# A change to a kernel

A Trainium2 kernel in raw Bass. Each change is traced through the code before it is run; then its result is given, and at the end why.

## The inputs

From the reference program:

~~~python
kernel_name = 'mk_gnn_preln_d2_gnn_r32_c346f4'
~~~

The reference program's inputs, by name, type and shape:

~~~text
x: float32 [3125, 128]
src: int32 [100000]
dst: int32 [100000]
edge_type_5: int32 [100000]
L0_gnn_Wq: float32 [128, 128]
L0_gnn_Wk: float32 [128, 128]
L0_gnn_Wv: float32 [128, 128]
L0_gnn_Wo: float32 [128, 128]
L0_gnn_bo: float32 [128]
L0_gnn_ln1_g: float32 [128]
L0_gnn_ln1_b: float32 [128]
L0_gnn_W1: float32 [128, 256]
L0_gnn_b1: float32 [256]
L0_gnn_W2: float32 [256, 128]
L0_gnn_b2: float32 [128]
L0_gnn_ln2_g: float32 [128]
L0_gnn_ln2_b: float32 [128]
L1_gnn_W_Q: float32 [5, 8, 128, 16]
L1_gnn_W_K: float32 [5, 8, 128, 16]
L1_gnn_W_V: float32 [5, 8, 128, 16]
L1_gnn_attn_bias: float32 [5, 8]
L1_gnn_out_proj_w: float32 [128, 128]
L1_gnn_out_proj_b: float32 [128]
L1_gnn_ln_gamma: float32 [128]
L1_gnn_ln_beta: float32 [128]
~~~

## The kernel

This version passes the check below. Parts that the changes do not touch are left out, as marked.

~~~python
from contextlib import ExitStack
import numpy as np
import concourse.bass as bass
from concourse import mybir
ALU = mybir.AluOpType
ACT = mybir.ActivationFunctionType
AX_X = mybir.AxisListType.X
PE = mybir.EngineType.PE
F32, BF16, F16, I32 = mybir.dt.float32, mybir.dt.bfloat16, mybir.dt.float16, mybir.dt.int32
P = 128
N = 3125
E = 100000
D = 128
H = 8
DH = D // H
R = 5
# ... lines 17 to 22 left out
NG = NB * SUBS
assert NB * NODES == N and GROUP * R <= P
NPAD = NB * P
# ... lines 26 to 32 left out
class Pass:
    def __init__(self, size, count, unit):
        self.size, self.count = size, count
        self.steps = -(-(T + count - 1) // (G * unit)) * unit
        self.items = self.steps * G
        self.cols = -(-(self.items + TURN) // P)
L0 = Pass(NODES, NB, 1)
L1 = Pass(GROUP, NG, RING)
GW = 2 * G
GWP = GW * P
WIDE_STEPS = L1.items // GW
CHUNK = NB // 5
BUFS = 4
# ... lines 46 to 65 left out
def over_blocks(eng, body, ring=2):
    assert NB % ring == 1
    for b in range(2 * ring):
        body(b, b % ring, b < 2)
    with eng.Fori(2, NB // ring) as i:
        for k in range(ring):
            body(i * ring + k, k, False)
    body(NB - 1, 0, False)
# ... lines 74 to 76 left out
def scalar_onehots(act, net, out, away, values, m, first, away_ready, made):
    if there(m - 1):
        act.wait_ge(made, m)
    for i in range(SHARE):
        last = act.activation(away[:, i, :], net.lane[:, :], ACT.Abs, bias=values[:, cols(first + i, 1)],
# ... lines 82 to 89 left out
def cols(start, size):
    return bass.ds(start, size)
# ... lines 92 to 95 left out
def build(nc, a, out):
    with ExitStack() as ctx:
        net = Net()
        net.nc, net.a, net.out = nc, a, out
        def sb(name, shape, dt):
            return ctx.enter_context(nc.sbuf_tensor(name, shape, dt))
# ... lines 102 to 141 left out
        with nc.sbuf_tensor("raw", [P, JT, KW, P], I32) as raw:
# ... lines 143 to 145 left out
        with nc.sbuf_tensor("q0", [P, NB * 3 * D], BF16) as q0:
            run(nodes0, q0)
            run(edges0, q0)
        run(nodes1)
        with nc.sbuf_tensor("q1", [P, NG * 3 * D], BF16) as q1:
            run(logits1, q1)
        with nc.sbuf_tensor("probs", [P, L1.items * H], F32) as probs:
            with nc.sbuf_tensor("rsum", [P, NG * 3 * H], BF16) as rsum:
# ... lines 154 to 178 left out
def load_edges(net, raw):
# ... lines 180 to 182 left out
    rest = E - (full * P + rows) * P
    with ExitStack() as ctx:
# ... lines 185 to 196 left out
        def _(sp):
            sp.wait_ge(padded, 4)
            body = full * P * P
            for k, name in enumerate(("dst", "src", "edge_type_5")):
# ... lines 201 to 205 left out
                sp.dma_start(raw[rows:rows + 1, full, k, 0:rest],
                             v[E - rest:E].rearrange("(p e) -> p e", p=1)).then_inc(loaded, 16)
# ... lines 208 to 216 left out
            sp.dma_start(raw[rows:rows + 1, full, 3, 0:rest + 1],
                         v[E - rest - 1:E].rearrange("(p e) -> p e", p=1)).then_inc(loaded, 16)
# ... lines 219 to 236 left out
def sort_edges(net):
# ... lines 238 to 242 left out
    with ExitStack() as ctx:
        def sb(name, shape, dt):
            return ctx.enter_context(nc.sbuf_tensor(name, shape, dt))
# ... lines 246 to 255 left out
        before = sb("before", [P, 1], F32)
# ... lines 257 to 263 left out
        first = sb("first", [1, 1], I32)
        count = sb("count", [1, NPAD], F32)
# ... lines 266 to 268 left out
        def _(pool):
            unsorted = pool.value_load(net.flag[0:1, 0:1], min_val=0, max_val=1)
            with pool.If(unsorted > 0):
                pool.memset(below[:, :], 1.0).then_inc(blank, 1)
                pool.memset(count[:, :], 0.0).then_inc(blank, 1)
                pool.memset(first[:, :], -1).then_inc(blank, 1)
# ... lines 275 to 277 left out
                pool.dma_start(counters[0:NPAD, :].rearrange("n a -> a n"), count[:, :]).then_inc(cleared, 16)
                pool.dma_start(counters[NPAD:NPAD + P, :].rearrange("n a -> a n"), count[:, 0:P])\
                    .then_inc(cleared, 16)
                pool.dma_start(sorted_[3 * P:3 * P + 1, :], first[:, :]).then_inc(cleared, 16)
# ... lines 282 to 308 left out
                    sweep(t, False)
                pool.dma_start(count[:, :], counters[0:NPAD, :].rearrange("n a -> a n")).then_inc(whole, 16)
                pool.wait_ge(prefixed, 2)
                pool.dma_start(counters[0:NPAD, :].rearrange("n a -> a n"), prefix[:, :]).then_inc(whole, 16)
                pool.wait_ge(whole, 32)
                with pool.Fori(0, T) as t:
                    sweep(t, True)
                pool.dma_start(net.edges[0:T, :],
                               sorted_[0:T * words, :].rearrange("(t w) a -> t (w a)", w=words)).then_inc(final, 16)
                pool.wait_ge(final, 16)
        @block.vector
        def _(dve):
            unsorted = dve.value_load(net.flag[0:1, 0:1], min_val=0, max_val=1)
            with dve.If(unsorted > 0):
                dve.wait_ge(blank, 4)
                def sweep(t, moving):
                    done = t + T if moving else t
                    steps_before = t * STEP2 + T * STEP1 if moving else t * STEP1
                    count_ = [0]
                    def chain(ins):
                        count_[0] += 1
                        ins.then_inc(v_done, 1)
                        dve.wait_ge(v_done, steps_before + count_[0])
                    dve.wait_ge(fetched, (done + 1) * 32)
                    chain(dve.tensor_copy(colf[:, 0:3], col[:, 0:3]))
                    chain(dve.tensor_copy(rowf[:, :], row[:, :]))
                    chain(dve.tensor_scalar(eq[:, :], rowf[:, :], colf[:, 0:1], None, ALU.is_equal))
                    chain(dve.tensor_reduce(total[:, :], eq[:, :], AX_X, ALU.add))
                    chain(dve.tensor_tensor(eq[:, :], eq[:, :], below[:, :], ALU.mult))
                    chain(dve.tensor_reduce(before[:, :], eq[:, :], AX_X, ALU.add))
                    chain(dve.tensor_scalar(t1[:, :], before[:, :], 0.0, None, ALU.is_gt))
                    chain(dve.tensor_scalar(t2[:, :], net.part1[:, :], float(DUMP), None, ALU.add))
                    chain(dve.tensor_tensor(t2[:, :], t2[:, :], colf[:, 0:1], ALU.subtract))
                    chain(dve.tensor_tensor(t2[:, :], t2[:, :], t1[:, :], ALU.mult))
                    chain(dve.tensor_tensor(at[:, 0:1], t2[:, :], colf[:, 0:1], ALU.add))
                    dve.wait_ge(based, (done + 1) * 16)
                    chain(dve.tensor_tensor(new[:, :], base[:, :], total[:, :], ALU.add))
                    if moving:
                        for k in range(2):
                            chain(dve.scalar_tensor_tensor(out=t1[:, :], in0=base[:, :], scalar=float(k),
                                                           in1=before[:, :], op0=ALU.add, op1=ALU.add))
                            chain(dve.tensor_copy(wide[:, :], t1[:, :]))
                            chain(dve.tensor_scalar(wide[:, :], wide[:, :], 7, None, ALU.logical_shift_right))
                            chain(dve.tensor_copy(t2[:, :], wide[:, :]))
                            chain(dve.scalar_tensor_tensor(out=t1[:, :], in0=t2[:, :], scalar=3.0 * P,
                                                           in1=t1[:, :], op0=ALU.mult, op1=ALU.add))
                            if k == 0:
                                for j in range(3):
                                    chain(dve.tensor_scalar(at[:, 1 + j:2 + j], t1[:, :], float(j * P), None,
                                                            ALU.add))
                            else:
                                chain(dve.tensor_scalar(at[:, 4:5], t1[:, :], 3.0 * P, None, ALU.add))
                    n = 5 if moving else 1
                    dve.tensor_copy(at_i[:, 0:n], at[:, 0:n]).then_inc(computed, 1)
                    assert count_[0] == (STEP2 if moving else STEP1)
                STEP1, STEP2 = 12, 26
                with dve.Fori(0, T) as t:
                    sweep(t, False)
                dve.wait_ge(whole, 16)
                dve.tensor_tensor_scan(prefix[:, :], spread(net.ones[0:1, 0:1], [1, NPAD]), count[:, :], 0.0,
                                       ALU.mult, ALU.add).then_inc(prefixed, 1)
                dve.wait_ge(prefixed, 1)
                dve.tensor_tensor(prefix[:, :], prefix[:, :], count[:, :], ALU.subtract).then_inc(prefixed, 1)
                with dve.Fori(0, T) as t:
                    sweep(t, True)
def items(net, lay):
    with ExitStack() as ctx:
        programs = item_programs(net, lay, ctx)
        block = ctx.enter_context(net.nc.Block())
        @block.gpsimd
        def _(pool):
            programs.pool(pool)
        @block.sync
        def _(sp):
            programs.load(sp)
            programs.store(sp)
        @block.scalar
        def _(act):
            programs.floats(act)
        @block.vector
# ... lines 389 to 394 stand in the diff
            programs.turn(pe)
def item_programs(net, lay, ctx):
    nc = net.nc
    J = lay.cols
    one = lay is L1
    name = "l1" if one else "l0"
    def sb(what, shape, dt):
        return ctx.enter_context(nc.sbuf_tensor(f"{name}_{what}", shape, dt))
    (numbered, loaded, v_done, compared, counted, located, gathered, floats, rows_ready, stored, made, turned,
     copied, got_blocks) = sems(
        nc, name, "numbered", "loaded", "vector_done", "compared", "counted", "located", "gathered", "floats",
        "rows_ready", "stored", "made", "turned", "copied", "got_blocks")
    own = sb("own", [P, J, KW, P], I32)
    words = sb("words", [P, KW, J, P], F32)
    w1 = sb("w1", [P, J, P], F32)
    w2 = sb("w2", [P, J, P], F32)
    outs = [sb(f"out{n}", [P, J, P], F32) for n in range(4 if one else 2)]
    rows16 = sb("rows16", [P, J, P], F16)
    start16 = sb("start16", [P, J, P], BF16)
    before = sb("before", [P, JT, J * P], BF16)
    last_dst = sb("last_dst", [P, JT], I32)
    last = sb("last", [P, JT], F32)
    tiles = sb("tiles", [P, JT], F32)
    line = sb("line", [P, J * P], F32)
    number = sb("number", [P, J], F32)
    tile_of = sb("tile_of", [P, J], F32)
    which = sb("which", [P, 4, J], F32)
    which_i = sb("which_i", [P, 3, J], I32)
    tile_i = sb("tile_i", [P, J], I32)
    block_rows = nc.dram_tensor(f"{name}_block_rows", [3, J * P], I32).ap()
    firsts = (net.groups1, net.blocks1, net.sums1) if one else (net.blocks0,)
    ps = net.psum
    def pool_(pool):
        for tile, pattern, step in ((tiles, [[P, JT]], 1), (number, [[P, J]], 1), (line, [[1, J * P]], 0)):
            pool.iota(tile[:, :], pattern, base=0, channel_multiplier=step,
                      allow_small_or_imprecise_dtypes=True).then_inc(numbered, 1)
        pool.wait_ge(located, 1)
        for j in range(J):
            pool.indirect_dma_start(own[:, j, :, :].rearrange("p k e -> p (k e)"), None, net.edges,
                                    bass.IndirectOffsetOnAxis(ap=tile_i[:, j:j + 1], axis=0))\
                .then_inc(gathered, 16)
    def load(sp):
        with nc.allow_non_contiguous_dma(reason="one word for each tile"):
            sp.dma_start(last_dst[:, :], net.edges.rearrange("(j p) c -> p j c", p=P)[:, :, P - 1])\
                .then_inc(loaded, 16)
        sp.wait_ge(located, 2)
        with nc.allow_non_contiguous_dma(reason="one word for each item"):
            for k in range(len(firsts)):
                sp.dma_start(block_rows[k].rearrange("(j p) -> p j", p=P), which_i[:, k, :]).then_inc(stored, 16)
        sp.wait_ge(stored, 16 * len(firsts))
        for k, tile in enumerate(firsts):
            sp.dma_start(tile[:, :], block_rows[k:k + 1, :]).then_inc(got_blocks, 16)
    def store(sp):
        sp.wait_ge(rows_ready, 1)
        sp.dma_start((net.key_rows if one else net.local_rows).rearrange("(j p e) -> p j e", p=P, e=P),
                     rows16[:, :, :]).then_inc(stored, 16)
        if one:
            sp.wait_ge(rows_ready, 2)
            sp.dma_start(net.start_rows.rearrange("(j p e) -> p j e", p=P, e=P), start16[:, :, :])\
                .then_inc(stored, 16)
        sp.wait_ge(stored, 16 * (len(firsts) + (2 if one else 1)))
        sp.wait_ge(got_blocks, 16 * len(firsts))
    def floats_(act):
        act.wait_ge(gathered, 16 * J)
        for k in range(KW if one else 2):
            act.copy(words[:, k, :, :], own[:, :, k, :]).then_inc(floats, 1)
    done = [0]
    def chained(dve):
        def chain(ins):
            done[0] += 1
            ins.then_inc(v_done, 1)
            dve.wait_ge(v_done, done[0])
        def quotient(dst, src, size):
            chain(dve.tensor_scalar(dst, src, 0.5, 1.0 / size, ALU.add, ALU.mult))
            chain(dve.tensor_scalar(dst, dst, -0.5, ROUND, ALU.add, ALU.add))
            chain(dve.tensor_scalar(dst, dst, -ROUND, None, ALU.add))
        return chain, quotient
    def locate(dve):
        chain, quotient = chained(dve)
        dve.wait_ge(loaded, 16)
        dve.wait_ge(numbered, 3)
        chain(dve.tensor_copy(last[:, :], last_dst[:, :]))
        quotient(last[:, :], last[:, :], lay.size)
        chain(dve.tensor_scalar(last[:, :], last[:, :], float(lay.count - 1), None, ALU.min))
        chain(dve.tensor_tensor(last[:, :], last[:, :], tiles[:, :], ALU.add))
        for j in range(JT):
            dve.tensor_scalar(before[:, j, :], line[:, :], last[:, j:j + 1], None, ALU.is_gt)\
                .then_inc(compared, 1)
        dve.wait_ge(counted, 1)
        chain(dve.tensor_scalar(tile_of[:, :], ps[:, 0:J], float(TPAD - 1), None, ALU.min))
        dve.tensor_copy(tile_i[:, :], tile_of[:, :]).then_inc(located, 1)
        chain(dve.tensor_tensor(which[:, 0, :], number[:, :], tile_of[:, :], ALU.subtract))
        chain(dve.tensor_scalar(which[:, 0, :], which[:, 0, :], float(lay.count - 1), None, ALU.min))
        quotient(which[:, 1, :], which[:, 0, :], SUBS if one else 1)
        quotient(which[:, 3, :], which[:, 0, :], PER_BANK)
        chain(dve.tensor_scalar(which[:, 3, :], which[:, 3, :], float(BANK - PER_BANK * 3 * H), None, ALU.mult))
        chain(dve.scalar_tensor_tensor(out=which[:, 2, :], in0=which[:, 0, :], scalar=3.0 * H,
                                       in1=which[:, 3, :], op0=ALU.mult, op1=ALU.add))
        dve.tensor_copy(which_i[:, :, :], which[:, 0:3, :]).then_inc(located, 1)
        chain(dve.tensor_scalar(which[:, 3, :], which[:, 1, :], -float(NODES), None, ALU.mult))
        chain(dve.tensor_scalar(which[:, 0, :], which[:, 0, :], -float(lay.size), None, ALU.mult))
    def derive(dve):
        chain, quotient = chained(dve)
        def less(first):
            return spread(first.unsqueeze(2), [P, J, P])
        dst, src, rel, prev = (words[:, k, :, :] for k in range(KW))
        dve.wait_ge(floats, 1)
        if one:
            sub, outside = w1[:, :, :], w2[:, :, :]
            chain(dve.tensor_tensor(sub, dst, less(which[:, 0, :]), ALU.add))
            chain(dve.tensor_scalar(outside, sub, 0.0, OUTSIDE, ALU.is_lt, ALU.mult))
            chain(dve.tensor_scalar(outs[1][:, :, :], sub, float(GROUP - 1), OUTSIDE, ALU.is_gt, ALU.mult))
            chain(dve.tensor_tensor(outside, outside, outs[1][:, :, :], ALU.add))
            dve.wait_ge(floats, 3)
            chain(dve.tensor_tensor(outs[1][:, :, :], rel, outside, ALU.add))
            chain(dve.scalar_tensor_tensor(out=outs[2][:, :, :], in0=sub, scalar=float(R),
                                           in1=outs[1][:, :, :], op0=ALU.mult, op1=ALU.add))
            dve.tensor_copy(rows16[:, :, :], outs[2][:, :, :]).then_inc(rows_ready, 1)
            chain(dve.tensor_tensor(outside, outside, dst, ALU.add))
            chain(dve.tensor_tensor(outs[0][:, :, :], outside, less(which[:, 3, :]), ALU.add))
            dve.wait_ge(floats, 4)
            chain(dve.tensor_tensor(w1[:, :, :], dst, prev, ALU.is_equal))
            dve.tensor_scalar(start16[:, :, :], w1[:, :, :], -1.0, BIG, ALU.add, ALU.mult)\
                .then_inc(rows_ready, 1)
        else:
            chain(dve.tensor_tensor(outs[0][:, :, :], dst, less(which[:, 3, :]), ALU.add))
            dve.tensor_copy(rows16[:, :, :], outs[0][:, :, :]).then_inc(rows_ready, 1)
        dve.wait_ge(floats, 2)
        quotient(w2[:, :, :], src, NODES)
        row = w2 if one else outs[1]
        chain(dve.scalar_tensor_tensor(out=row[:, :, :], in0=w2[:, :, :], scalar=float(P - NODES), in1=src,
                                       op0=ALU.mult, op1=ALU.add))
        if one:
# ... lines 528 to 533 stand in the diff
            dve.tensor_copy(out[:, :], ps[:, base:base + J * P]).then_inc(copied, 1)
    def count(pe):
        pe.wait_ge(compared, JT)
        for c in range(J):
            for j in range(JT):
                mm = pe.matmul(ps[:, c:c + 1], before[:, j, c * P:(c + 1) * P], net.ones16[:, 0:1],
                               start=(j == 0), stop=(j == JT - 1))
        mm.then_inc(counted, 1)
    def turn(pe):
        pe.wait_ge(made, 1)
        for n, tile in enumerate(outs):
            if n >= 2:
                pe.wait_ge(copied, n - 1)
            for j in range(J):
# ... lines 548 to 558 stand in the diff
    dve.wait_ge(stats, NB * turn)
    st, mv, tmp = net.st, net.mv, net.tmp
    mean, var, half, both = mv[:, :, 0], mv[:, :, 1], tmp[:, 0, :], tmp[:, 1, :]
    steps = (
        lambda: dve.tensor_tensor(mean, st[:, :, 1], st[:, :, 4], ALU.add),
        lambda: dve.tensor_tensor(half, st[:, :, 1], st[:, :, 4], ALU.subtract),
        lambda: dve.tensor_tensor(both, st[:, :, 2], st[:, :, 5], ALU.add),
        lambda: dve.tensor_scalar(mean, mean, 0.5, None, ALU.mult),
        lambda: dve.tensor_tensor(half, half, half, ALU.mult),
        lambda: dve.tensor_scalar(both, both, 1.0 / D, None, ALU.mult),
        lambda: dve.scalar_tensor_tensor(out=var, in0=half, scalar=0.25, in1=both, op0=ALU.mult, op1=ALU.add),
    )
    for n, step in enumerate(steps):
        if n >= 3:
            dve.wait_ge(aggr, len(steps) * (turn - 1) + n - (0 if n == 6 else 2))
        step().then_inc(aggr, 1)
AGGR = 7
def layer_norm_scale(dve, net, std_ready, scale_ready, turn):
    dve.wait_ge(std_ready, turn)
    dve.reciprocal(net.rstd[:, :], net.rstd[:, :]).then_inc(scale_ready, 1)
    dve.wait_ge(scale_ready, 2 * turn - 1)
    dve.scalar_tensor_tensor(out=net.shift[:, :], in0=net.mv[:, :, 0], scalar=-1.0, in1=net.rstd[:, :],
                             op0=ALU.mult, op1=ALU.mult).then_inc(scale_ready, 1)
def layer_norm_std(act, net, eps, aggr, std_ready, turn):
    act.wait_ge(aggr, AGGR * turn)
    act.activation(net.rstd[:, :], net.mv[:, :, 1], ACT.Sqrt, bias=eps[:, 0:1], scale=1.0).then_inc(std_ready, 1)
def normalize(act, net, dst, src, func, scale_ready, turn, normed):
    act.wait_ge(scale_ready, 2 * turn)
    for b in range(NB):
        act.activation(dst[:, b, :], src[:, b, :], func, bias=net.shift[:, b:b + 1], scale=net.rstd[:, b:b + 1])\
            .then_inc(normed, 1)
def block_of(tile, b):
    return tile[:, cols(b, 1), :].rearrange("p b d -> p (b d)")
def split3(dve, hi, mid, lo, src, rest, ready, base):
    dve.tensor_copy(hi, src).then_inc(ready, 1)
    dve.wait_ge(ready, base + 1)
    dve.tensor_tensor(rest, src, hi, ALU.subtract).then_inc(ready, 1)
    dve.wait_ge(ready, base + 2)
    dve.tensor_copy(mid, rest).then_inc(ready, 1)
    dve.wait_ge(ready, base + 3)
    dve.tensor_tensor(lo, rest, mid, ALU.subtract).then_inc(ready, 1)
def nodes0(net, q0):
    nc, a = net.nc, net.a
    with ExitStack() as ctx:
        def sb(name, shape, dt):
            return ctx.enter_context(nc.sbuf_tensor(name, shape, dt))
        (blank, x_loaded, w_loaded, stats, aggr, std_ready, scale_ready, normed, turned, copied, product,
         evacuated, parts) = sems(
            nc, "n0", "blank", "x_loaded", "w_loaded", "stats", "aggr", "std_ready", "scale_ready", "normed",
            "turned", "copied", "product", "evacuated", "parts")
        stores = sems(nc, "n0", *[f"store{k}" for k in range(BUFS)])
        w = sb("w_qkv0", [P, 3 * D], F32)
        eps = sb("eps", [P, 1], F32)
        ht = sb("ht", [P, 2, P], F32)
        qkv = sb("qkv", [P, BUFS, 3 * D], F32)
        rest = sb("rest", [P, D], F32)
        ps = net.psum
        programs = item_programs(net, L1, ctx)
        block = ctx.enter_context(nc.Block())
        @block.gpsimd
        def _(pool):
# ... lines 620 to 636 stand in the diff
            sp.wait_ge(blank, 1)
            for b in range(0, NB, NB // 5):
                sp.dma_start(net.x[0:NODES, b:b + NB // 5, :],
                             x[b * NODES:(b + NB // 5) * NODES, :].rearrange("(b p) d -> p b d", p=NODES))\
                    .then_inc(x_loaded, 16)
            for j, name in enumerate(("L0_gnn_Wq", "L0_gnn_Wk", "L0_gnn_Wv")):
                sp.dma_start(w[:, j * D:(j + 1) * D], a[name]).then_inc(w_loaded, 16)
            programs.load(sp)
            def store(b, k, first):
                sp.wait_ge(evacuated, b + 1)
                sp.dma_start(net.kv0[cols(b * P, P), :], qkv[:, k, D:3 * D]).then_inc(stores[k], 16)
            over_blocks(sp, store, BUFS)
            programs.store(sp)
            for k in range(BUFS):
                sp.wait_ge(stores[k], 16 * len(range(k, NB, BUFS)))
        @block.vector
        def _(dve):
            programs.locate(dve)
            dve.wait_ge(x_loaded, 80)
# ... lines 656 to 661 stand in the diff
            layer_norm_std(act, net, eps, aggr, std_ready, 1)
            normalize(act, net, net.h, net.x, ACT.Relu, scale_ready, 1, normed)
            programs.floats(act)
            def evacuate(b, k, first, do=(True, True)):
                if do[0]:
                    act.wait_ge(turned, b + 1)
                    act.copy(ht[:, k % 2, :], ps[:, (4 + k % 2) * BANK:(4 + k % 2) * BANK + P]).then_inc(copied, 1)
                if do[1] and there(b - 1):
                    j = (k - 1) % BUFS
                    act.wait_ge(product, b)
                    if there(b - 1 - BUFS):
                        act.wait_ge(parts, (b - BUFS) * 4)
                        act.wait_ge(stores[j], (b - 1 - j) * (16 // BUFS))
                    act.copy(qkv[:, j, :], ps[:, (6 + j % 2) * BANK:(6 + j % 2) * BANK + 3 * D])\
                        .then_inc(evacuated, 1)
            over_blocks(act, evacuate, BUFS)
            evacuate(NB, 1, False, (False, True))
        @block.tensor
        def _(pe):
            programs.count(pe)
            pe.wait_ge(w_loaded, 48)
            def project(b, k, first, do=(True, True)):
                if do[0]:
                    pe.wait_ge(normed, b + 1)
                    if not first:
                        pe.wait_ge(copied, b - 1)
                    pe.transpose(ps[:, (4 + k) * BANK:(4 + k) * BANK + P], block_of(net.h, b), net.ident[:, :])\
                        .then_inc(turned, 1)
                if do[1] and there(b - 1):
                    j = 1 - k
                    pe.wait_ge(copied, b)
                    if there(b - 3):
                        pe.wait_ge(evacuated, b - 2)
                    pe.matmul(ps[:, (6 + j) * BANK:(6 + j) * BANK + 3 * D], ht[:, j, :], w[:, :],
                              start=True, stop=True).then_inc(product, 1)
            over_blocks_unrolled(pe, project)
            project(NB, 1, False, (False, True))
            programs.turn(pe)
def clear_banks(pe, net, n):
    for k in range(n):
        last = pe.matmul(net.psum[:, k * BANK:(k + 1) * BANK], net.zeros[:, 0:P], net.zeros[:, :],
                         start=True, stop=False, skip_group_check=True)
    return last
def block_registers(nc, row, n, most, g=G):
    _, v = nc.values_load_multi_w_load_instructions(
        row[0:1, cols(n * g, g)], engines=[PE], min_val=0, max_val=most,
        skip_runtime_bounds_check_because="blocks of items are clamped when they are made")
    return v
def edges0(net, q0):
    nc = net.nc
    Z = NB * D
    LAST = L0.steps - 1
    with ExitStack() as ctx:
        def sb(name, shape, dt):
            return ctx.enter_context(nc.sbuf_tensor(name, shape, dt))
        (passed_pool, idx_ready, onehot_t, onehot, queries, prod_ready, score_ready, clipped, exp_ready, msg_ready, added,
         ) = sems(nc, "m0", "passed_pool", "idx_ready", "onehot_t", "onehot", "queries", "prod_ready", "score_ready",
                  "clipped", "exp_ready", "msg_ready", "added")
        gathered = sems(nc, "m0", *[f"gathered{s}" for s in range(RING)])
        rows_loaded = sems(nc, "m0", *[f"rows_loaded{s}" for s in range(RING)])
        kv = sb("kv", [P, RING, G, 2 * D], F32)
        idx = sb("idx", [P, RING, G], I32)
        rows = sb("rows", [P, RING, GP], F16)
        oht = sb("oht", [P, 2, GP], BF16)
        oh = sb("oh", [P, RING, G, P], F32)
        prod = sb("prod", [P, 2, GP], F32)
        score = sb("score", [P, 2, G * H], F32)
        clip = sb("clip", [P, 2, G * H], F32)
        msg = sb("msg", [P, RING, G, D + H], F32)
        qe = net.psum[:, 7 * BANK:8 * BANK]
        block = ctx.enter_context(nc.Block())
        @block.gpsimd
        def _(pool):
            def gather(n, s, turn):
                pool.wait_ge(idx_ready, n + 1)
                if there(n - RING):
                    pool.wait_ge(msg_ready, n - (RING - 1))
                settle(pool, passed_pool)
                for i in range(G):
                    pool.indirect_dma_start(kv[:, s, i, :], None, net.kv0,
# ... lines 742 to 745 left out
        def _(sp):
            def load(n, s, turn):
# ... lines 748 to 751 left out
            over_turns(sp, L0.steps, load)
# ... lines 753 to 808 left out
        def _(pe):
            clear_banks(pe, net, 7)
            def expand(n, s):
# ... lines 812 to 815 left out
                for i in range(G):
                    for part in range(3):
                        last = pe.matmul(qe[:, i * D:(i + 1) * D], oht[:, s % 2, i * P:(i + 1) * P],
                                         q0[:, cols(blocks[i] * (3 * D) + part * D, D)],
                                         start=(part == 0), stop=(part == 2))
# ... lines 821 to 838 left out
def nodes1(net):
    nc, a = net.nc, net.a
    Z = NB * D
    with ExitStack() as ctx:
        def sb(name, shape, dt):
            return ctx.enter_context(nc.sbuf_tensor(name, shape, dt))
        (w_loaded, r_loaded, v_done, turned, copied, product, taken, stats, aggr, std_ready, scale_ready, normed,
         ready, hidden, relued, evacuated, parts, blank) = sems(
            nc, "n1", "w_loaded", "r_loaded", "vector_done", "turned", "copied", "product", "taken", "stats",
            "aggr", "std_ready", "scale_ready", "normed", "ready", "hidden", "relued", "evacuated", "parts",
            "blank")
        stores = sems(nc, "n1", *[f"store{k}" for k in range(BUFS)])
# ... lines 851 to 863 left out
        qkv = sb("qkv1", [P, BUFS, R, 3 * D], F32)
        rest = sb("rest1", [P, R * D], F32)
        q_parts = sb("q_parts", [P, BUFS, R, 3, D], BF16)
# ... lines 867 to 871 left out
        def _(sp):
# ... lines 873 to 883 left out
            def store(b, k, first):
                sp.wait_ge(evacuated, (b + 1) * R)
                sp.dma_start(net.kv1[cols(b * (P * R), P * R), :].rearrange("(p r) c -> p r c", r=R),
                             qkv[:, k, :, D:3 * D]).then_inc(stores[k], 16)
                sp.wait_ge(parts, (b + 1) * 4)
                sp.dma_start(net.q1_parts[cols(b * (P * R), P * R), :].rearrange("(p r) c -> p (r c)", r=R),
                             q_parts[:, k, :, :, :].rearrange("p r s d -> p (r s d)")).then_inc(stores[k], 16)
            over_blocks(sp, store, BUFS)
            for k in range(BUFS):
                sp.wait_ge(stores[k], 32 * len(range(k, NB, BUFS)))
# ... lines 894 to 897 left out
        def _(dve):
# ... lines 899 to 913 left out
            def take(b, k, first):
                dve.wait_ge(product, b + 1)
                dve.tensor_tensor(block_of(net.h, b), ps[:, (2 + k) * BANK:(2 + k) * BANK + D],
                                  block_of(net.h, b), ALU.add).then_inc(taken, 1)
            over_blocks(dve, take)
# ... lines 919 to 921 left out
            for c in range(0, NB, CHUNK):
                part = slice(c, c + CHUNK)
                dve.wait_ge(normed, c + CHUNK)
                chain(dve.tensor_tensor(t1[:, part, :], t1[:, part, :], row(1, CHUNK), ALU.mult))
                signal(dve.tensor_tensor(t1[:, part, :], t1[:, part, :], row(2, CHUNK), ALU.add), 2 + c // CHUNK)
                chain(dve.tensor_tensor(net.h[:, part, :], t1[:, part, :], row(3, CHUNK), ALU.add))
            def take2(b, k, first):
# ... lines 929 to 931 left out
            over_blocks(dve, take2)
# ... lines 933 to 935 left out
            for c in range(0, NB, CHUNK):
                part = slice(c, c + CHUNK)
                dve.wait_ge(normed, NB + c + CHUNK)
                chain(dve.tensor_tensor(t1[:, part, :], t1[:, part, :], row(4, CHUNK), ALU.mult))
                chain(dve.tensor_tensor(t1[:, part, :], t1[:, part, :], row(5, CHUNK), ALU.add))
                chain(dve.tensor_tensor(net.x[:, part, :], t1[:, part, :], net.x[:, part, :], ALU.add))
# ... lines 942 to 945 left out
            def split(b, k, first):
                dve.wait_ge(evacuated, (b + 1) * R)
                if there(b - BUFS):
                    dve.wait_ge(stores[k], (b - k) * (32 // BUFS))
                part = [q_parts[:, k, :, s, :] for s in range(3)]
                split3(dve, *part, qkv[:, k, :, 0:D], rest[:, :].rearrange("p (r d) -> p r d", d=D), parts, b * 4)
            over_blocks(dve, split, BUFS)
        @block.scalar
        def _(act):
            act.wait_ge(blank, 1)
            def copy(b, k, first):
                act.wait_ge(turned, b + 1)
                act.copy(at[:, k, :], ps[:, k * BANK:k * BANK + P]).then_inc(copied, 1)
            over_blocks(act, copy)
            layer_norm_std(act, net, eps, aggr, std_ready, 1)
            normalize(act, net, t1, net.h, ACT.Identity, scale_ready, 1, normed)
            def ff(b, k, first, do=(True, True)):
# ... lines 963 to 971 left out
            over_blocks(act, ff)
# ... lines 973 to 977 left out
            def evacuate(b, k, first, do=(True, True)):
# ... lines 979 to 981 left out
                if do[1] and there(b - 1):
                    j = (k - 1) % BUFS
                    if there(b - 1 - BUFS):
                        act.wait_ge(parts, (b - BUFS) * 4)
                        act.wait_ge(stores[j], (b - 1 - j) * (32 // BUFS))
                    for r in range(R):
                        act.wait_ge(banked, b * R + (r + 1 - R))
                        act.copy(qkv[:, j, r, :], ps[:, (2 + r) * BANK:(2 + r) * BANK + 3 * D])\
                            .then_inc(evacuated, 1)
            over_blocks(act, evacuate, BUFS)
            evacuate(NB, 1, False, (False, True))
        @block.tensor
        def _(pe):
            pe.wait_ge(ready, 1)
            pe.wait_ge(w_loaded, 16 * (4 + len(names)))
            def out_proj(b, k, first, do=(True, True)):
                if do[0]:
                    if not first:
# ... lines 1000 to 1010 left out
            def ff(b, k, first, do=(True, True, True)):
                j = 1 - k
                if do[0]:
                    if b % CHUNK == 0:
                        pe.wait_ge(ready, 2 + b // CHUNK)
                    if not first:
# ... lines 1017 to 1040 left out
            def project(b, k, first, do=(True, True)):
                if do[0]:
                    pe.wait_ge(normed, b + (2 * NB + 1))
                    if not first:
# ... lines 1045 to 1047 left out
                if do[1] and there(b - 1):
                    j = 1 - k
                    pe.wait_ge(copied, b + 2 * NB)
                    for r in range(R):
                        if there(b - 2):
                            pe.wait_ge(evacuated, (b - 1) * R + (r + 1 - R))
# ... lines 1054 to 1058 left out
def logits1(net, q1):
# ... lines 1060 to 1063 left out
    with ExitStack() as ctx:
        def sb(name, shape, dt):
            return ctx.enter_context(nc.sbuf_tensor(name, shape, dt))
# ... lines 1067 to 1107 left out
        def _(sp):
# ... lines 1109 to 1116 left out
            def load(n, s, turn):
# ... lines 1118 to 1128 left out
            over_turns(sp, L1.steps, load)
# ... lines 1130 to 1220 left out
        def _(pe):
            def expand(n, s):
# ... lines 1223 to 1227 left out
                for i in range(G):
                    for part in range(3):
                        last = pe.matmul(ps[:, o * BANK + i * D:o * BANK + (i + 1) * D],
                                         oht[:, o, i * P:(i + 1) * P],
                                         q1[:, cols(groups[i] * (3 * D) + part * D, D)],
                                         start=(part == 0), stop=(part == 2))
# ... lines 1234 to 1252 left out
def sums1(net, probs, rsum):
    nc = net.nc
    LAST = WIDE_STEPS - 1
    with ExitStack() as ctx:
        def sb(name, shape, dt):
            return ctx.enter_context(nc.sbuf_tensor(name, shape, dt))
        (passed_sp, passed_act, passed_pe, passed_dve, scanned, turned, diff_ready, least_ready, onehot, exp_ready, added, blank, v_done, split,
         hi_ready, left_ready, parts_ready) = sems(
            nc, "s1", "passed_sp", "passed_act", "passed_pe", "passed_dve", "scanned", "turned", "diff_ready", "least_ready", "onehot", "exp_ready", "added", "blank",
            "vector_done", "split", "hi_ready", "left_ready", "parts_ready")
# ... lines 1263 to 1273 left out
        parts = sb("parts", [P, RING, GW, 3, H], BF16)
# ... lines 1275 to 1277 left out
        rest = sb("rest_s", [P, NG * H], F32)
# ... lines 1279 to 1284 left out
        def _(pool):
            pool.memset(low[:, :], -BIG).then_inc(blank, 1)
            def split_(n, s, turn):
                hi, mid, lo = (parts[:, s, :, k, :] for k in range(3))
# ... lines 1289 to 1291 left out
                pool.tensor_tensor(left[:, :, :], exps[:, s, :].rearrange("p (g h) -> p g h", h=H), hi, ALU.subtract)\
# ... lines 1293 to 1295 left out
                pool.tensor_copy(mid, left[:, :, :]).then_inc(left_ready, 1)
                pool.wait_ge(left_ready, n * 2 + 2)
                pool.tensor_tensor(lo, left[:, :, :], mid, ALU.subtract).then_inc(parts_ready, 1)
            over_turns(pool, WIDE_STEPS, split_)
        @block.sync
        def _(sp):
            def load(n, s, turn):
# ... lines 1303 to 1313 left out
            over_turns(sp, WIDE_STEPS, load)
        @block.vector
        def _(dve):
# ... lines 1317 to 1336 left out
            def diffs(m, s, turn):
# ... lines 1338 to 1340 left out
                dve.scalar_tensor_tensor(out=diff[:, o, :], in0=ps[:, (SUM_BANKS + o) * BANK:(SUM_BANKS + o) * BANK + GW * RH],
                                         scalar=NEG, in1=logit[:, s, :], op0=ALU.max, op1=ALU.subtract)\
# ... lines 1343 to 1372 left out
            part = [rsum[:, :].rearrange("p (g s h) -> p g s h", s=3, h=H)[:, :, s, :] for s in range(3)]
            split3(dve, *part, rs[:, :].rearrange("p (g h) -> p g h", h=H),
                   rest[:, :].rearrange("p (g h) -> p g h", h=H), split, 0)
        @block.scalar
        def _(act):
            def exponentials(m, s):
# ... lines 1379 to 1384 left out
                act.copy(parts[:, s, :, 0, :], exps[:, s, :].rearrange("p (g h) -> p g h", h=H))\
# ... lines 1386 to 1407 left out
        def _(pe):
# ... lines 1409 to 1419 left out
            def add(m, s):
# ... lines 1421 to 1424 left out
                for i in range(GW):
                    last = pe.matmul(ps[:, cols(sums[i], 3 * H)], oh[:, s, i, :],
                                     parts[:, s, i, :, :].rearrange("p a h -> p (a h)"),
# ... lines 1428 to 1436 left out
def values1(net, probs, rsum):
# ... lines 1438 to 1442 left out
    with ExitStack() as ctx:
        def sb(name, shape, dt):
            return ctx.enter_context(nc.sbuf_tensor(name, shape, dt))
# ... lines 1446 to 1459 left out
        def _(sp):
            def load(n, s, turn):
# ... lines 1462 to 1466 left out
            over_turns(sp, WIDE_STEPS, load)
        @block.scalar
        def _(act):
            def load(pair):
                act.dma_start(rows[:, :], net.key_rows[cols(pair * (PG * P), PG * P)].partition_broadcast(P))\
                    .then_inc(rows_loaded, 16)
            load(0)
            with act.Fori(1, PAIRS + 1) as pair:
                act.wait_ge(onehot_t, pair)
                load(pair)
# ... lines 1477 to 1537 left out
def nodes2(net):
    nc, a = net.nc, net.a
    with ExitStack() as ctx:
        def sb(name, shape, dt):
            return ctx.enter_context(nc.sbuf_tensor(name, shape, dt))
# ... lines 1543 to 1572 left out
        def _(dve):
# ... lines 1574 to 1581 left out
            def take(b, k, first):
                dve.wait_ge(product, b + 1)
                dve.tensor_tensor(block_of(net.h, b), ps[:, (2 + k) * BANK:(2 + k) * BANK + D],
                                  block_of(net.h, b), ALU.add).then_inc(taken, 1)
            over_blocks(dve, take)
# ... lines 1587 to 1589 left out
            for c in range(0, NB, CHUNK):
                part = slice(c, c + CHUNK)
                dve.wait_ge(normed, c + CHUNK)
                chain(dve.tensor_tensor(t1[:, part, :], t1[:, part, :], row(1, CHUNK), ALU.mult))
                chain(dve.tensor_tensor(t1[:, part, :], t1[:, part, :], row(2, CHUNK), ALU.add))
                dve.tensor_tensor(t1[:, part, :], t1[:, part, :], net.x[:, part, :], ALU.add).then_inc(finished, 1)
        @block.scalar
        def _(act):
# ... lines 1598 to 1600 left out
            def copy(b, k, first):
                act.wait_ge(turned, b + 1)
                act.copy(at[:, k, :], ps[:, k * BANK:k * BANK + P]).then_inc(copied, 1)
            over_blocks(act, copy)
# ... lines 1605 to 1607 left out
        def _(pe):
# ... lines 1609 to 1612 left out
            def out_proj(b, k, first, do=(True, True)):
                if do[0]:
                    if not first:
# ... lines 1616 to 1642 left out
~~~

## The check

Each version is built for the chip and then run in the instruction-level simulator with its race detector on. The run must end, and the outputs must be finite and agree with the reference within bounds. A version can fail by a data race, a semaphore race, a deadlock, NaN or inf, wrong values, a read of memory that it has not written, or a refusal by the build. The simulator fills memory that was never written with NaN and refuses most reads of bytes that still belong to an earlier tile.

## Change 1, to the kernel above

~~~diff
--- before.py
+++ after.py
@@ -389,6 +389,7 @@
         def _(dve):
             programs.locate(dve)
             programs.derive(dve)
+            programs.take(dve)
         @block.tensor
         def _(pe):
             programs.count(pe)
@@ -528,6 +529,7 @@
             chain(dve.scalar_tensor_tensor(out=outs[3][:, :, :], in0=row[:, :, :], scalar=float(R), in1=rel,
                                            op0=ALU.mult, op1=ALU.add))
         dve.sem_inc(made, 1)
+    def take(dve):
         for n, out in enumerate((net.local1, net.rel, net.key, net.src1) if one else (net.local0, net.src0)):
             base = (n % 2) * 2 * BANK
             dve.wait_ge(turned, n + 1)
@@ -548,11 +550,12 @@
                 base = (n % 2) * 2 * BANK + j * P
                 mm = pe.transpose(ps[:, base:base + P], tile[:, j, :], net.ident[:, :])
             mm.then_inc(turned, 1)
-    return Programs(pool_, load, store, floats_, locate, derive, count, turn)
+    return Programs(pool_, load, store, floats_, locate, derive, take, count, turn)
 class Programs:
-    def __init__(self, pool, load, store, floats, locate, derive, count, turn):
+    def __init__(self, pool, load, store, floats, locate, derive, take, count, turn):
         self.pool, self.load, self.store, self.floats = pool, load, store, floats
-        self.locate, self.derive, self.count, self.turn = locate, derive, count, turn
+        self.locate, self.derive, self.take = locate, derive, take
+        self.count, self.turn = count, turn
 def layer_norm_stats(dve, net, src, stats, aggr, turn, collect=True):
     for b in range(NB if collect else 0):
         dve.bn_stats(net.st[:, b, :], src[:, b, :]).then_inc(stats, 1)
@@ -620,17 +623,6 @@
             pool.memset(net.x[:, :, :], 0.0).then_inc(blank, 1)
             pool.memset(eps[:, :], EPS).then_inc(blank, 1)
             programs.pool(pool)
-            def split(b, k, first):
-                hi, mid, lo = (q0[:, cols(b * (3 * D) + s * D, D)] for s in range(3))
-                pool.wait_ge(evacuated, b + 1)
-                pool.tensor_copy(hi, qkv[:, k, 0:D]).then_inc(parts, 1)
-                pool.wait_ge(parts, b * 4 + 1)
-                pool.tensor_tensor(rest[:, :], qkv[:, k, 0:D], hi, ALU.subtract).then_inc(parts, 1)
-                pool.wait_ge(parts, b * 4 + 2)
-                pool.tensor_copy(mid, rest[:, :]).then_inc(parts, 1)
-                pool.wait_ge(parts, b * 4 + 3)
-                pool.tensor_tensor(lo, rest[:, :], mid, ALU.subtract).then_inc(parts, 1)
-            over_blocks(pool, split, BUFS)
         @block.sync
         def _(sp):
             x = a["x"]
@@ -656,6 +648,12 @@
             layer_norm_stats(dve, net, net.x, stats, aggr, 1)
             layer_norm_scale(dve, net, std_ready, scale_ready, 1)
             programs.derive(dve)
+            def split(b, k, first):
+                dve.wait_ge(evacuated, b + 1)
+                part = [q0[:, cols(b * (3 * D) + s * D, D)] for s in range(3)]
+                split3(dve, *part, qkv[:, k, 0:D], rest[:, :], parts, b * 4)
+            over_blocks(dve, split, BUFS)
+            programs.take(dve)
         @block.scalar
         def _(act):
             act.wait_ge(blank, 2)
~~~

### Trace

1. The hunks, in order.
   - `items`: `programs.take(dve)` is added after `programs.derive(dve)`.
   - `derive`: the tail loop (waits `turned`, reads PSUM at `base`, increments `copied`) becomes `take`.
   - `Programs`: one new member, `take`, between `derive` and `count`.
   - `nodes0`, gpsimd: the `split` loop is removed (q0, qkv, `rest`, semaphores `evacuated` and `parts`).
   - `nodes0`, vector: after `derive` come a `split` through `split3`, `over_blocks(dve, split, BUFS)`, then `take`.

2. Are the names bound? The return is `Programs(pool_, load, store, floats_, locate, derive, take, count, turn)` and the constructor takes `locate, derive, take, count, turn` in the same order. `take` uses `net`, `one`, `ps`, `J`, `turned` and `copied`, all belonging to `item_programs`. It uses neither `chain` nor `quotient`, so nothing local to `derive` is lost. The two printed callers, `items` and `nodes0`, both call `take`. Without that call `copied` would never rise and `turn` would stop at n = 2 for L1.

3. In `items`, `derive` followed at once by `take` gives the same Vector instruction sequence as before: the `made` increment, then the wait on `turned`. L0 has two outputs and L1 has four. That caller is unchanged in effect.

4. In `nodes0`, does the new Vector order close a cycle? The Vector order is `locate`, statistics, scale, `derive`, `split` 0..24, `take`. ScalarE runs `layer_norm_std`, `normalize`, `programs.floats`, then `evacuate`. `derive` waits on `floats`, which waits on `gathered`, which Pool issues after `located` 1, incremented in `locate`. None of these needs `split`, so Vector reaches `split(0)`.

5. First blocks: `split(0)` waits `evacuated` 1. ScalarE's body b = 1 copies block 0 after `act.wait_ge(product, b)`, that is 1. PE produces product 1 in its body b = 1 after `copied` 1. Bodies 1 to 4 evacuate blocks 0 to 3 with no wait on `parts`, if `there` means a non-negative block. Body 5 (block 4, slot 0) has b-1-BUFS = 0 and waits `parts` ≥ (5-4)*4 = 4, which are the four increments of `split(0)`. Vector gives these having needed only `evacuated` 1.

6. Middle and end: body b = 12 (block 11, slot 3) waits `parts` ≥ 32, so blocks 0 to 7 are split, block 7 having used slot 3. The Vector loop is 0..7 static, `Fori(2, 6)` for 8..23, then `body(24, 0)`, since NB is 25. The final `evacuate(NB, 1, ...)` writes block 24 into slot 0 after `parts` ≥ 84, so blocks 0 to 20 are split, block 20 being the last in slot 0. `split(24)` then waits `evacuated` 25. All of them can be met.

7. Does PE's `turn` hold anything that `split` needs? PE runs `count`, all of `project`, then `turn`. `project` waits on `normed`, this stage's `copied` and `evacuated`, never on the item programs' `copied`. After `project(NB, ...)`, `turn` waits `made` 1, incremented before `split`. It transposes n = 0 and 1, and at n = 2 waits `copied` 1, which comes from `take` once `split` ends. The order that would have hung is `split` after `take`: `take` waits for `turned`, reached only after all of `project`, while ScalarE stops at block 4 for `parts`. The diff puts `over_blocks(dve, split, BUFS)` ahead of `programs.take(dve)`, so the cycle does not form.

8. SP: `programs.load(sp)` waits `located` 2 and the `block_rows[k]` stores that follow. `store` waits `evacuated` b+1 and increments `stores[k]`. `programs.store` waits `rows_ready`, incremented inside `derive`, so the postponed `take` delays nothing there.

9. Are same-engine hazards covered inside `split3`? The Trainium skill's Vector engine page says that the pipeline drain does not make a same-engine read-after-write safe, so each link needs a semaphore. `hi` increments to 4b+1 and the wait base+1 precedes the subtraction; `rest` is waited at 4b+2 before `mid`; `mid` at 4b+3 before `lo`. These are the removed Pool waits, number for number.

10. Can `rest` be overwritten while the previous block's `lo` still reads it? `lo` of block b-1 is increment 4b and is not waited at once. Block b's write of `rest` follows `wait_ge(ready, 4b+1)`. Only Vector increments `parts`, and the count reaches 4b+1 only when every earlier one, `lo` included, has come. For b = 1 that is 5. The write is ordered.

11. The qkv slots: `split` reads columns 0:D and SP stores D:3D, both after `evacuated`. ScalarE's rewrite waits for `parts` and `stores[j]`. With only one incrementing engine left on `parts`, no other increment can satisfy a wait early.

12. PSUM: `take` reads from 0 or 2*BANK, while `project` and `evacuate` use banks 4 to 7. J's value is left out, but these bases are unaltered. `take` reads behind `turned` n+1, and each base is rewritten behind `copied` n-1: n = 2 waits for the copy of n = 0, and n = 3 for that of n = 1.

13. Legal operands? `qkv` and `rest` are F32 and q0 is BF16, all in SBUF. `nodes1` already runs `split3` on Vector with this dtype mix and `b * 4` under a loop register. Runtime column slices of SBUF on Vector already appear as `block_of(net.h, b)`. The two-tensor inputs all start at partition 0, so the mixed-quadrant hang does not arise. q0's columns b*384 + s*128 cover 0..9599 once.

14. Is the final `lo` safe for `edges0`? No wait follows increment 100. `take` comes next on Vector, and its own last copy was already the unwaited end of this block before the change, with `src1` read in later stages. The block's end, whose code is not printed, therefore already has to cover Vector's pending writes. Pool now ends with the gathers, whose completion ScalarE waits for in `floats`.

15. Weighing: the riskiest point is Vector carrying both `split` and the copies that `turn` awaits. The line order `over_blocks(dve, split, BUFS)` before `programs.take(dve)` closes it, and the count in `split3` closes the reuse of `rest`. The arithmetic is the same as in the removed Pool code. The forecast is a pass; what remains is unseen builder limits such as Vector registers.

Verdict before the run: it passes the check (chance of passing: 92 in 100).

### Result

The version passed the check.

## Why change 1 passed

A near version deadlocked:

~~~text
DeadlockException: Deadlock detected!
simulate(): machine quiescent with 17 timeline(s) still parked — deadlock:
  core 0 I-1257: parked on SemWait { wait: SyncWait { sync_type: semaphore, id: 112, ant_name: Some("n0_parts"), wait_mode: sem_ge_imm, wait_value: Some(4), wait_reg: None }, receive_overhead_ns: 4 }
  core 0 I-1439: parked on SemWait { wait: SyncWait { sync_type: semaphore, id: 109, ant_name: Some("n0_copied"), wait_mode: sem_ge_imm, wait_value: Some(7), wait_reg: None }, receive_overhead_ns: 12 }
[cut]
~~~

From that version to this one:

~~~diff
--- before.py
+++ after.py
@@ -390,4 +390,5 @@
             programs.locate(dve)
             programs.derive(dve)
+            programs.take(dve)
         @block.tensor
         def _(pe):
@@ -529,4 +530,5 @@
                                            op0=ALU.mult, op1=ALU.add))
         dve.sem_inc(made, 1)
+    def take(dve):
         for n, out in enumerate((net.local1, net.rel, net.key, net.src1) if one else (net.local0, net.src0)):
             base = (n % 2) * 2 * BANK
@@ -549,9 +551,10 @@
                 mm = pe.transpose(ps[:, base:base + P], tile[:, j, :], net.ident[:, :])
             mm.then_inc(turned, 1)
-    return Programs(pool_, load, store, floats_, locate, derive, count, turn)
+    return Programs(pool_, load, store, floats_, locate, derive, take, count, turn)
 class Programs:
-    def __init__(self, pool, load, store, floats, locate, derive, count, turn):
+    def __init__(self, pool, load, store, floats, locate, derive, take, count, turn):
         self.pool, self.load, self.store, self.floats = pool, load, store, floats
-        self.locate, self.derive, self.count, self.turn = locate, derive, count, turn
+        self.locate, self.derive, self.take = locate, derive, take
+        self.count, self.turn = count, turn
 def layer_norm_stats(dve, net, src, stats, aggr, turn, collect=True):
     for b in range(NB if collect else 0):
@@ -651,4 +654,5 @@
                 split3(dve, *part, qkv[:, k, 0:D], rest[:, :], parts, b * 4)
             over_blocks(dve, split, BUFS)
+            programs.take(dve)
         @block.scalar
         def _(act):
~~~

In `nodes0`, Vector now carries both `split` and the copies that PE's `turn` needs. The easiest break is their order.

PE runs all of `project` before `programs.turn(pe)`, so the item programs' `turned` (not the stage's own semaphore of that name) cannot rise earlier. ScalarE's `evacuate` waits `act.wait_ge(parts, (b - BUFS) * 4)`, first at b = 5 for 4. `over_blocks(dve, split, BUFS)` before `programs.take(dve)` keeps it right: `split` needs only `evacuated`, and `take` comes after.

The near version had the copy loop still at the end of `derive`, ahead of `split`. Vector would wait for `turned` 1 with no `parts` given. Its message fits: one wait parked on `n0_parts` 4, the value at b = 5. By then ScalarE has made six `copied` increments, and `n0_copied` 7 is PE's `pe.wait_ge(copied, b)` at b = 7. The engines behind the instruction ids and Vector's own wait are not printed, so those matches are likely.

In the original kernel `split` ran on Pool, so the copies in `derive` blocked nothing there. The rule comes from the code: each engine takes its stream in order, so a wait placed before the work that satisfies it, through the other engines, never ends. The near version shows this in the simulator; no chip was run.

The trace in hindsight. The forecast was right. Step 7 decided it: it named the hanging order, with ScalarE stopping at block 4 for `parts`, and the line order that avoids it. The near run's `n0_parts` 4 agrees. Steps 5 and 6 recount correctly: 4 at b = 5, 32 at b = 12, 84 at the last call.



Step 12 left J open because its value is not printed, and step 14 inferred the block's end from unprinted code. The pass settles these, and step 15's doubt about builder limits, for the build and simulator only. The hazard chain of steps 9 and 10 was closed by the `parts` waits in the code.

To carry over. When work moves to another engine's queue, check which waits already stand ahead of it there, and trace whether meeting them needs, through the other engines, the signals that the moved work gives.
